# A change to a kernel

A Trainium2 kernel in Tile for eight cores. Each change is traced through the code before it is run; then its result is given, and at the end why.

## The inputs

From the reference program:

~~~python
kernel_name = 'mk_prb_d2_jaxref_r8_20e143'
~~~

The reference program's inputs, by name, type and shape, before any split over the cores:

~~~text
L0_attn_x: bfloat16 [16, 512, 128]
L0_attn_W_kv_down: bfloat16 [128, 128]
L0_attn_W_k_up: bfloat16 [128, 128]
L0_attn_W_v_up: bfloat16 [128, 128]
L0_attn_W_q: bfloat16 [128, 128]
L0_attn_W_q_rope: bfloat16 [128, 32]
L0_attn_W_k_rope: bfloat16 [128, 32]
L0_attn_W_o: bfloat16 [128, 128]
L0_ffn_norm_gamma: bfloat16 [128]
L0_ffn_slot_norm_gamma: bfloat16 [128]
L0_ffn_slot_embeds: bfloat16 [8, 64, 128]
L0_ffn_w1: bfloat16 [8, 128, 512]
L0_ffn_b1: bfloat16 [8, 512]
L0_ffn_w2: bfloat16 [8, 512, 128]
L0_ffn_b2: bfloat16 [8, 128]
L1_attn_w_kv_down: bfloat16 [128, 128]
L1_attn_w_kv_up: bfloat16 [128, 2048]
L1_attn_w_q: bfloat16 [128, 1024]
L1_attn_w_out: bfloat16 [1024, 128]
L1_ffn_gate_w: bfloat16 [16, 128]
L1_ffn_expert_bias: bfloat16 [16]
L1_ffn_w_gate: bfloat16 [16, 128, 128]
L1_ffn_w_up: bfloat16 [16, 128, 128]
L1_ffn_w_down: bfloat16 [16, 128, 128]
L1_ffn_shared_gate_w: bfloat16 [128, 128]
L1_ffn_shared_up_w: bfloat16 [128, 128]
L1_ffn_shared_down_w: bfloat16 [128, 128]
~~~

## The kernel

This version passes the check below.

~~~python
import numpy as np
import concourse.bass as bass
import concourse.tile as tile
from concourse import mybir
F32 = mybir.dt.float32
F16 = mybir.dt.float16
BF16 = mybir.dt.bfloat16
ALU = mybir.AluOpType
ACT = mybir.ActivationFunctionType
AX = mybir.AxisListType
def input_shard_spec():
    return {"L0_attn_x": (("core_a", "core_b", "hbm"), None, None)}
def _consts():
    import ml_dtypes
    p = np.arange(128)
    c = {}
    c["ident"] = np.eye(128)
    elo = np.zeros((128, 128)); ehi = np.zeros((128, 128))
    elo[p, p % 64] = 1; ehi[p, 64 + p % 64] = 1
    c["elo"] = elo; c["ehi"] = ehi
    r = (p % 64)[:, None]
    col = np.arange(64)[None, :]
    ehi[p % 64 == 63, 0:64] = 1; ehi[p % 64 == 63, 127] = 0
    c["mt"] = np.where((col > r) | (r == 63), -1e30, 0.0)
    slo = np.zeros((128, 128)); shi = np.zeros((128, 128))
    slo[p, p % 64] = 1; slo[p % 64 == 0, 64:] = 1; slo[p % 64 == 0, 0] = 0
    shi[p, 64 + p % 64] = 1
    c["slo"] = slo; c["shi"] = shi
    c["tt"] = np.where((r > col), -1e30, 0.0)
    c["tt0"] = np.where((r > col) | (r == 0), -1e30, 0.0)
    c["m0"] = np.where(col > r, -1e30, 0.0)
    sel = np.zeros((128, 4, 128))
    for i in range(4):
        sel[2 * i, i] = 1; sel[8 + 2 * i, i] = 1
        sel[64 + 2 * i + 1, i] = 1; sel[72 + 2 * i + 1, i] = 1
    c["sel"] = sel.reshape(128, 512)
    place = np.zeros((128, 4, 128))
    for s in range(4):
        for i in range(32):
            place[32 * s + i, s, i] = 1
    c["place"] = place.reshape(128, 512)
    esel = np.zeros((128, 512))
    for e in range(8):
        esel[e, 64 * e:64 * e + 64] = 1
    c["esel"] = esel
    offs, arrs, o = {}, [], 0
    for k, v in c.items():
        offs[k] = (o, v.shape[1]); arrs.append(v); o += v.shape[1]
    bf = np.concatenate(arrs, 1).astype(ml_dtypes.bfloat16)
    km = np.zeros((128, 12), np.float32)
    km[0:32] = 1
    for i in range(12):
        km[32 + 8 * i:40 + 8 * i, i] = 1
    inv = 1.0 / 10000.0 ** (np.arange(0, 32, 2, dtype=np.float32) / 32)
    fr = np.outer(np.arange(512, dtype=np.float32), inv).astype(np.float32)
    cs = np.cos(fr).T.astype(np.float32)
    sn = np.sin(fr).T.astype(np.float32)
    cos32 = np.concatenate([cs, cs], 0); sin32 = np.concatenate([-sn, sn], 0)
    cs16 = np.concatenate([np.tile(cos32, (4, 1)), np.tile(sin32, (4, 1))], 1).astype(np.float16)
    return bf, offs, cs16, km
def kernel(tc, ins, outs):
    from contextlib import ExitStack
    nc = tc.nc
    with ExitStack() as es:
        es.enter_context(nc.allow_low_precision(reason="fp16 intermediates"))
        k = Kernel()
        k.nc, k.tc = nc, tc
        k.I = {n: v[:] for n, v in ins.items()}
        k.out = outs[0][:]
        k.wp = es.enter_context(tc.sbuf_pool(name="w", bufs=1))
        k.sp = es.enter_context(tc.sbuf_pool(name="s", bufs=2))
        k.pp = es.enter_context(tc.sbuf_pool(name="pt", bufs=3))
        k.st_pool = es.enter_context(tc.psum_pool(name="st", bufs=2))
        k.g_pool = es.enter_context(tc.psum_pool(name="g", bufs=1))
        k.run()
SHARED = {"q10": "eet0", "q11": "eet1", "k10": "ee0", "k11": "ee1", "v10": "rawgu", "y10": "hT", "de": "hT", "vy11": "w12",
          "x1": "wkvu", "ln20xl": "ln10xl", "ln21xl": "ln10xr", "rawd": "yT1", "mine": "zz0", "every0": "eet0", "every1": "eet1", "wTd": "zz1"}
class Kernel:
    def W(self, shape, dt, name):
        return self.wp.tile(shape, dt, name=name, tag=SHARED.get(name, name))
    def G(self, shape=None, dt=F32, name=None):
        acc = (name or "").startswith("acc")
        return self.g_pool.tile(shape or [128, 512], dt, name=name or "g", tag="acc" if acc else "s", bufs=1 if acc else 3)
    def heat(self, tile, n, start=False):
        for _ in range(n):
            self.mm(tile[:, 288:512], self.ones16[:], self.hot[:], start, False)
    def S(self, shape, dt, name, bufs=None):
        return self.sp.tile(shape, dt, name=name, tag=name, bufs=bufs)
    def mm(self, o, l, r, start=True, stop=True):
        return self.nc.tensor.matmul(o, lhsT=l, rhs=r, start=start, stop=stop, skip_group_check=True)
    def copy(self, eng, o, i, mul=None):
        nc = self.nc
        if eng is nc.scalar:
            nc.scalar.copy(o, i) if mul is None else nc.scalar.mul(o, i, mul)
        else:
            eng.tensor_copy(o, i) if mul is None else eng.tensor_scalar(o, i, mul, None, ALU.mult)
    def C(self, k):
        o, n = self.offs[k]
        return self.cb[:, o:o + n]
    def pow_(self, o, i, n, half):
        self.last_pow = self.nc.gpsimd.tensor_tensor(o, i, self.powc[:, 8:8 + n] if half else self.powc[:, 0:n], ALU.pow)
    def transposes(self, srcs, o_psum, dt):
        for j, s in enumerate(srcs):
            self.nc.tensor.transpose(o_psum[:, j, :], s, self.id16[:] if dt == F16 else self.C("ident"))
    def load(self, name, shape, src, eng=None, dt=BF16):
        t = self.W(shape, dt, name)
        (eng or self.nc.sync).dma_start(out=t[:], in_=src)
        return t
    def const_loads(self):
        nc, W = self.nc, self.W
        bfc, self.offs, cs16, km = _consts()
        self.bf_d = nc.inline_tensor(bfc, name="cbf")
        self.cs_d = nc.inline_tensor(cs16, name="ccs")
        self.km_d = nc.inline_tensor(km, name="ckm")
        self.id16 = W([128, 128], F16, "id16")
        self.ones16 = W([128, 128], F16, "ones16")
        self.powc = W([128, 16], F32, "powc")
        nc.vector.memset(self.powc[:, 0:8], -0.5)
        nc.vector.memset(self.powc[:, 8:16], 0.5)
        nc.vector.memset(self.ones16[:], 1.0)
        self.hot = W([128, 224], F16, "hot")
        nc.gpsimd.memset(self.hot[:], 0.5)
        self.heat(self.G(name="accheat"), 60, True)
        self.hls = [W([128, 4, 128], BF16, f"hl{j}") for j in range(2)]
        for h in self.hls:
            nc.gpsimd.memset(h[:], 0.0)
    def loads(self):
        nc, I, W, load = self.nc, self.I, self.W, self.load
        P = nc.gpsimd
        self.xt = load("xt", [128, 2, 4, 128], I["L0_attn_x"].rearrange("b (p t) d -> p b t d", t=4))
        self.cb = W([128, self.bf_d.shape[1]], BF16, "cb")
        nc.scalar.dma_start(out=self.cb[:], in_=self.bf_d[:])
        self.wkd = load("wkd", [128, 128], I["L0_attn_W_kv_down"])
        self.wku = load("wku", [128, 128], I["L0_attn_W_k_up"], nc.scalar)
        self.wkr = load("wkr", [128, 32], I["L0_attn_W_k_rope"])
        self.wqr = load("wqr", [128, 32], I["L0_attn_W_q_rope"])
        self.wq0 = load("wq0", [128, 128], I["L0_attn_W_q"])
        self.wvu = load("wvu", [128, 128], I["L0_attn_W_v_up"])
        self.cs = load("cs", [128, 1024], self.cs_d[:], None, F16)
        self.kmc = load("kmc", [128, 12], self.km_d[:], None, F32)
        self.slot = load("slot", [128, 4, 128], I["L0_ffn_slot_embeds"].rearrange("e s d -> (e s) d").rearrange("(t p) d -> p t d", p=128))
        self.gam = W([128, 2], BF16, "gam")
        nc.sync.dma_start(out=self.gam[:, 0:1], in_=I["L0_ffn_norm_gamma"].unsqueeze(1))
        nc.sync.dma_start(out=self.gam[:, 1:2], in_=I["L0_ffn_slot_norm_gamma"].unsqueeze(1))
        self.b1p = W([128, 512], BF16, "b1p")
        P.memset(self.b1p[:], 0.0)
        self.gwr = W([128, 128], BF16, "gwr")
        P.memset(self.gwr[:], 0.0)
        nc.sync.dma_start(out=self.b1p[0:8, :], in_=I["L0_ffn_b1"])
        self.w12 = W([128, 8192], BF16, "w12")
        self.w1 = self.w12[:, 0:4096].rearrange("p (e h) -> p e h", e=8)
        self.w2 = self.w12[:, 4096:8192].rearrange("p (e d) -> p e d", d=128)
        nc.sync.dma_start(out=self.w1, in_=I["L0_ffn_w1"].rearrange("e d h -> d e h"))
        nc.sync.dma_start(out=self.w2, in_=I["L0_ffn_w2"].rearrange("e (c p) d -> p (e c) d", p=128))
        self.b2bc = W([128, 4, 128], BF16, "b2bc")
        b2v = I["L0_ffn_b2"].rearrange("(j a) d -> a j d", a=2)
        for a in range(2):
            nc.sync.dma_start(out=self.b2bc[64 * a:64 * a + 64], in_=b2v[a].partition_broadcast(64))
        self.wo0 = load("wo0", [128, 128], I["L0_attn_W_o"])
        self.wkd1 = load("wkd1", [128, 128], I["L1_attn_w_kv_down"])
        self.wkvu = load("wkvu", [128, 2048], I["L1_attn_w_kv_up"])
        self.wq1 = load("wq1", [128, 1024], I["L1_attn_w_q"])
        nc.sync.dma_start(out=self.gwr[0:16, :], in_=I["L1_ffn_gate_w"])
        self.ebias = W([128, 16], BF16, "ebias")
        nc.sync.dma_start(out=self.ebias[:], in_=I["L1_ffn_expert_bias"].partition_broadcast(128))
        self.raw = {}
        for nm, k, sk in (("g", "w_gate", "shared_gate_w"), ("u", "w_up", "shared_up_w"), ("d", "w_down", "shared_down_w")):
            if nm == "g":
                rawgu = W([128, 2, 17, 128], BF16, "rawgu")
            t = W([128, 17, 128], BF16, "rawd") if nm == "d" else rawgu[:, "gu".index(nm)]
            nc.sync.dma_start(out=t[:, 0:16, :], in_=I["L1_ffn_" + k].rearrange("e i d -> i e d"))
            nc.sync.dma_start(out=t[:, 16, :], in_=I["L1_ffn_" + sk])
            self.raw[nm] = t
        self.wo1 = load("wo1", [128, 8, 128], I["L1_attn_w_out"].rearrange("(c p) d -> p c d", p=128))
    def prep_l0(self):
        nc, W, G, mm = self.nc, self.W, self.G, self.mm
        V, P = nc.vector, nc.gpsimd
        V.tensor_copy(self.id16[:], self.C("ident"))
        gp = G([128, 1, 128], BF16)
        self.transposes([self.wkd[:]], gp, BF16)
        wkT = W([128, 128], BF16, "wkT")
        V.tensor_copy(wkT[:], gp[:, 0, :])
        rsw = W([128, 4, 32], BF16, "rsw")
        for src, o in ((self.wqr, 0), (self.wkr, 2)):
            P.tensor_copy(rsw[:, o, :], src[:])
            P.tensor_copy(rsw[:, o + 1, 0:16], src[:, 16:32])
            P.tensor_copy(rsw[:, o + 1, 16:32], src[:, 0:16])
        g0 = G()
        mm(g0[:, 0:128], wkT[:], self.wku[:])
        mm(g0[:, 256:320], wkT[:], rsw[:, 2:4, :].rearrange("p a b -> p (a b)"))
        mm(g0[:, 128:256], wkT[:], self.wvu[:])
        self.wzq = W([128, 2, 128], F16, "wzq")
        self.wzk = W([128, 2, 128], F16, "wzk")
        V.memset(self.wzq[:], 0.0)
        V.memset(self.wzk[:], 0.0)
        wr = self.wr = W([128, 2, 2, 32], F16, "wr")
        for ab in range(2):
            P.tensor_copy(wr[:, ab, 0, :], rsw[:, ab, :])
        V.tensor_copy(wr[:, :, 1, :], g0[:, 256:320].rearrange("p (a r) -> p a r", a=2))
        P.tensor_copy(self.wzq[:, 0, 32:128], self.wq0[:, 0:96])
        P.tensor_copy(self.wzq[:, 1, 32:64], self.wq0[:, 96:128])
        V.tensor_copy(self.wzk[:, 0, 32:128], g0[:, 0:96])
        V.tensor_copy(self.wzk[:, 1, 32:64], g0[:, 96:128])
        self.wv0 = W([128, 128], F16, "wv0")
        V.tensor_copy(self.wv0[:], g0[:, 128:256])
    def prep_l1(self):
        nc, W, G, mm = self.nc, self.W, self.G, self.mm
        gp = G([128, 2, 128], BF16)
        self.transposes([self.wkd1[:], self.gwr[:]], gp, BF16)
        wkT1 = W([128, 2, 128], BF16, "wkT1")
        nc.vector.tensor_copy(wkT1[:], gp[:])
        self.gwT = wkT1[:, 1, 0:16]
        self.wkv = W([128, 2048], F16, "wkv")
        for j in range(4):
            yield
            g = G()
            mm(g[:], wkT1[:, 0, :], self.wkvu[:, 512 * j:512 * j + 512])
            nc.vector.tensor_copy(self.wkv[:, 512 * j:512 * j + 512], g[:])
    def prep_ffn(self, nm):
        G = self.G
        t = self.W([128, 17, 128], BF16, "wT" + nm)
        for c0 in range(0, 17, 8):
            n = min(8, 17 - c0)
            g = G([128, 8, 128], BF16)
            self.transposes([self.raw[nm][:, c0 + j, :] for j in range(n)], g, BF16)
            self.nc.vector.tensor_copy(t[:, c0:c0 + n, :], g[:, 0:n, :])
            self.wT[nm] = t
            yield
    def stats(self, mv, srcs):
        V = self.nc.vector
        for t, src in enumerate(srcs):
            stt = self.S([128, 6], F32, "bst", 4)
            V.bn_stats(stt[:], src)
            V.bn_aggr(mv[:, t, :], stt[:])
    def norm_in(self):
        nc, W = self.nc, self.W
        V, P, A = nc.vector, nc.gpsimd, nc.scalar
        mv = W([128, 8, 2], F32, "lmv")
        sq = W([128, 16], F32, "lsq")
        rstd = W([128, 8], F32, "lrstd")
        xl = W([128, 2, 4, 128], F16, "ln10xl")
        for b in range(2):
            bs = slice(4 * b, 4 * b + 4)
            self.stats(mv[:, bs], [self.xt[:, b, t, :] for t in range(4)])
            V.tensor_scalar(sq[:, bs], mv[:, bs, 1], 1e-5, None, ALU.add)
            A.activation(sq[:, bs], sq[:, bs], ACT.Sqrt)
            V.reciprocal(rstd[:, bs], sq[:, bs])
            for t in range(4):
                V.tensor_scalar(xl[:, b, t, :], self.xt[:, b, t, :], mv[:, 4 * b + t, 0:1], rstd[:, 4 * b + t:4 * b + t + 1], ALU.subtract, ALU.mult)
            self.xlT.append(self.transposed(xl[:, b], f"xlT{b}", A, True))
        A.activation(sq[:, 8:16], mv[:, :, 1], ACT.Sqrt, scale=128.0)
        n1 = W([128, 8], F32, "ln1")
        P.tensor_tensor(n1[:], sq[:, 8:16], rstd[:], ALU.mult)
        sc = W([128, 8], F32, "lsc")
        V.tensor_scalar(sc[:], n1[:], 1e-12, None, ALU.max)
        V.reciprocal(sc[:], sc[:])
        xr = W([128, 2, 4, 128], F16, "ln10xr")
        for b in range(2):
            for t in range(4):
                P.tensor_scalar(xr[:, b, t, :], xl[:, b, t, :], sc[:, 4 * b + t:4 * b + t + 1], float(128 ** 0.5), ALU.mult, ALU.mult)
        self.xr = [xr[:, b] for b in range(2)]
    def layernorm(self, src, pfx):
        nc, W = self.nc, self.W
        V = nc.vector
        mv = W([128, 4, 2], F32, pfx + "mv")
        self.stats(mv, [src[:, t, :] for t in range(4)])
        ve = W([128, 4], F32, pfx + "ve")
        V.tensor_scalar(ve[:], mv[:, :, 1], 1e-5, None, ALU.add)
        rstd = W([128, 4], F32, pfx + "rstd")
        self.pow_(rstd[:], ve[:], 4, False)
        xl = W([128, 4, 128], F16, pfx + "xl")
        for t in range(4):
            V.tensor_scalar(xl[:, t, :], src[:, t, :], mv[:, t, 0:1], rstd[:, t:t + 1], ALU.subtract, ALU.mult)
        return xl
    def transposed(self, src, name, eng, natural):
        g = self.G([128, 4, 128], F16)
        self.transposes([src[:, t, :] for t in range(4)], g, F16)
        o = self.W([128, 512], F16, name)
        if natural:
            self.copy(eng, o.rearrange("d (p t) -> d t p", t=4), g[:])
        else:
            self.copy(eng, o[:], g.rearrange("d t p -> d (t p)"))
        return o
    def slots_stats(self):
        nc, W = self.nc, self.W
        P, A = nc.gpsimd, nc.scalar
        smv = W([128, 4, 2], F32, "smv")
        self.stats(smv, [self.slot[:, t, :] for t in range(4)])
        sn2 = W([128, 4], F32, "sn2")
        P.tensor_tensor(sn2[:], smv[:, :, 0], smv[:, :, 0], ALU.mult)
        P.tensor_tensor(sn2[:], sn2[:], smv[:, :, 1], ALU.add)
        self.sni = W([128, 4], F32, "sni")
        last = A.activation(self.sni[:], sn2[:], ACT.Sqrt, scale=128.0)
        warm = W([128, 1], F32, "warm")
        self.after(A.activation(warm[:], self.powc[:, 0:1], ACT.Exp), last)
    def slots_norm(self):
        nc, W = self.nc, self.W
        V, P = nc.vector, nc.gpsimd
        sni = self.sni
        V.tensor_scalar(sni[:], sni[:], 1e-12, None, ALU.max)
        V.reciprocal(sni[:], sni[:])
        snh = W([128, 4, 128], F16, "snh")
        for t in range(4):
            V.tensor_scalar(snh[:, t, :], self.slot[:, t, :], sni[:, t:t + 1], None, ALU.mult)
        gamf = self.gamf = W([128, 2], F32, "gamf")
        V.tensor_copy(gamf[:], self.gam[:])
        gg = W([128, 1], F32, "gg")
        V.scalar_tensor_tensor(gg[:], gamf[:, 0:1], float(128 ** 0.5), gamf[:, 1:2], ALU.mult, ALU.mult)
        gsn = self.G([128, 4, 128], F16)
        self.transposes([snh[:, t, :] for t in range(4)], gsn, F16)
        self.snT = W([128, 512], F16, "snT")
        V.tensor_scalar(self.snT[:], gsn.rearrange("p t q -> p (t q)"), gg[:], None, ALU.mult)
    def rope(self):
        W, V = self.W, self.nc.vector
        gA, gB = self.G(), self.G()
        for b in range(2):
            for ab, g in ((0, gA), (1, gB)):
                self.mm(g[64 * b:64 * b + 64, :], self.wr[:, ab].rearrange("p a r -> p (a r)"), self.xlT[b][:])
        ra = W([128, 512], F16, "ra")
        rb = W([128, 512], F16, "rb")
        self.rp = W([128, 512], F16, "rope")
        V.tensor_tensor(ra[:], gA[:], self.cs[:, 0:512], ALU.mult)
        V.tensor_tensor(rb[:], gB[:], self.cs[:, 512:1024], ALU.mult)
        V.tensor_tensor(self.rp[:], ra[:], rb[:], ALU.add)
    def l0_proj(self, b):
        W, V, A, P, mm = self.W, self.nc.vector, self.nc.scalar, self.nc.gpsimd, self.mm
        zz = W([128, 2, 2, 512], F16, f"zz{b}")
        kms = []
        v = W([128, 4, 16, 9], F16, f"v0{b}")
        P.memset(v[:, :, :, 8:9], 1.0)
        self.pr[b] = (zz, kms, v)
        for z in range(2):
            for s, w in ((1, self.wzk), (0, self.wzq)):
                g = self.G()
                mm(g[:], w[:, z, :], self.xlT[b][:], True, False)
                mm(g[:], self.C("place")[:, 128 * (2 * b + s):128 * (2 * b + s) + 128], self.rp[:], False, True)
                self.copy(V if s or b else A, zz[:, z, s, :], g[:])
                yield
            for h in range(12 * z, 16 if z else 12):
                if h % 8 == 0:
                    kms.append(self.pp.tile([128, 8, 512], F16, name="km", tag="cbc", bufs=4))
                o, m = kms[h // 8][:, h % 8, :], self.kmc[:, h % 12:h % 12 + 1]
                if b and h % 2:
                    P.tensor_scalar(o, zz[:, z, 1, :], m, 0.0, ALU.mult, ALU.add)
                else:
                    V.tensor_scalar(o, zz[:, z, 1, :], m, None, ALU.mult)
                if h % 4 == 3:
                    yield
            if z == 0:
                g = self.G()
                for t in range(4):
                    mm(g[:, 128 * t:128 * t + 128], self.xlT[b][:, 128 * t:128 * t + 128], self.wv0[:])
                V.tensor_copy(v[:, :, :, 0:8], g.rearrange("p (t h d) -> p t h d", t=4, h=16))
                yield
    def att_max(self, M, q, k, i, half=True):
        mm, V, C = self.mm, self.nc.vector, self.C
        rows = [slice(0, 64), slice(64, 128)]
        for parts in (((3, 0),), ((2, 0),), ((1, 0), (0, 256))):
            gs = [self.G(name="S") for _ in rows]
            for qb, o in parts:
                n = 128 * (qb + 1)
                for a, g in enumerate(gs):
                    r = rows[a] if half else slice(0, 128)
                    mm(g[:, o:o + n], q[a][r, 128 * qb:128 * qb + 128], k[a][r, 0:n], o == 0, False)
            for sel, m, d in (("elo", "m0", 128), ("ehi", "mt", 64)):
                for g, r in zip(gs, rows):
                    for qb, o in parts:
                        e = o + 128 * (qb + 1) - d
                        mm(g[:, e:e + 64], C(sel)[r, :], C(m)[r, :], False, d == 64)
            for a, g in enumerate(gs):
                for qb, o in parts:
                    V.tensor_reduce(M[:, qb, 2 * i + a:2 * i + a + 1], g[:, o:o + 128 * (qb + 1)], AX.X, ALU.max, negate=True)
            yield
    def att_mT(self, M):
        P = self.nc.gpsimd
        self.hi = getattr(self, "hi", 0) + 1
        hl = self.hls[self.hi % 2]
        V = self.nc.vector
        V.tensor_copy(hl[:, :, 0:8], M[:])
        V.tensor_tensor(hl[:, :, 8:16], M[:], hl[:, :, 0:8], ALU.subtract)
        V.tensor_copy(hl[:, :, 64:80], hl[:, :, 0:16])
        g = self.G([128, 4, 128], BF16, name="gmT")
        self.transposes([hl[:, t, :] for t in range(4)], g, BF16)
        mT = self.S([128, 512], BF16, "mT")
        V.tensor_copy(mT[:], g.rearrange("p t q -> p (t q)"))
        return mT
    def att_exp(self, q, k, i, mT, scale, half=True):
        mm, C = self.mm, self.C
        dt = F16 if mT is not None else BF16
        pt = self.pp.tile([128, 2, 10, 128], dt, name="pt", tag="pt")
        rows = [slice(0, 64), slice(64, 128)]
        for base, parts in ((0, ((0, 0),)), (4, ((1, 0), (3, 384))), (8, ((2, 0),))):
            stp = self.st_pool.tile([128, 2, 512], F32, name="st", tag="st")
            sts = [stp[:, a, :] for a in range(2)]
            w = sum(512 - 128 * kb for kb, _ in parts)
            for kb, o in parts:
                n = 512 - 128 * kb
                for a, st in enumerate(sts):
                    r = rows[a] if half else slice(0, 128)
                    mm(st[:, o:o + n], k[a][r, 128 * kb:128 * kb + 128], q[a][r, 128 * kb:512], o == 0, mT is None)
            if mT is not None:
                for kb, o in parts:
                    n = 512 - 128 * kb
                    for st, r in zip(sts, rows):
                        mm(st[:, o:o + n], C("sel")[r, 128 * i:128 * i + 128], mT[r, 128 * kb:512], False, False)
                for sel, m, d in (("slo", "tt0", 0), ("shi", "tt", 64)):
                    for st, r in zip(sts, rows):
                        for kb, o in parts:
                            mm(st[:, o + d:o + d + 64], C(sel)[r, :], C(m)[r, :], False, d == 64)
            nb = w // 128
            ex = self.nc.scalar.activation(pt[:, :, base:base + nb, :], stp[:, :, 0:w].rearrange("p a (j q) -> p a j q", q=128), ACT.Exp, scale=scale)
            self.after(ex, *self.gelus)
            self.exps.append(ex)
            if mT is None:
                d = pt[:, :, base:base + nb:3, :] if nb == 4 and base else pt[:, :, base:base + 1, :]
                self.nc.gpsimd.affine_select(out=d, in_=d, pattern=[[0, 2], [0, d.shape[2]], [1, 128]],
                                             compare_op=ALU.is_ge, fill=0.0, base=0, channel_multiplier=-1)
            yield pt
    PB = (0, 4, 8, 7)
    def pv(self, o, pt, a, vt, h, first):
        for qb in range(4):
            for kb in range(qb + 1):
                self.mm(o[:, qb, :], pt[:, a, self.PB[kb] + qb - kb, :], vt[:, kb, h, :], first, qb == 3 and kb == 3)
                first = False
    def l0_attn(self, b, zz, kms, v, safe, z):
        if z == 0:
            self.ys[b] = self.W([128, 4, 16, 8], F16, f"y0{b}")
        y = self.ys[b]
        prev = None
        mT = None
        q = lambda i: [zz[:, (8 * z + 2 * i + a) // 12, 0, :] for a in range(2)]
        k = lambda i: [kms[z][:, 2 * i + a, :] for a in range(2)]
        if safe:
            M = self.S([128, 4, 8], F32, "M")
            for i in range(4):
                yield from self.att_max(M, q(i), k(i), i, False)
            mT = self.att_mT(M)
        for i in range(4):
            for c, pt in enumerate(self.att_exp(q(i), k(i), i, mT, float(40 ** -0.5), False)):
                if prev and c < 2:
                    self.l0_pv(b, y, v, prev, c)
                yield
            prev = (pt, z, i)
        for a in range(2):
            self.l0_pv(b, y, v, prev, a)
            yield
    def l0_pv(self, b, y, v, prev, a):
        V = self.nc.vector
        pt, z, i = prev
        if i == 0 and a == 0:
            self.acc0 = self.G(name="acc0")
        acc = self.acc0[:, 0:288].rearrange("p (t h d) -> p t h d", t=4, h=8)
        self.pv(acc[:, :, 2 * i + a, :], pt, a, v, 8 * z + 2 * i + a, i == 0 and a == 0)
        if i == 3 and a == 1:
            rc = self.RC[:, 2 * b + z]
            V.reciprocal(rc, acc[:, :, :, 8:9])
            V.tensor_tensor(y[:, :, 8 * z:8 * z + 8, :], acc[:, :, :, 0:8], rc.to_broadcast([128, 4, 8, 8]), ALU.mult)
    def moe_side(self, b, side):
        mm, V, A = self.mm, self.nc.vector, self.nc.scalar
        l, r = (self.snT, self.xrT[b]) if side == 0 else (self.xrT[b], self.snT)
        if side == 0 and b == 0:
            self.de = self.W([128, 2, 4, 512], F16, "de")
        if side == 0:
            self.ee[b] = self.W([128, 2, 4, 512], F16, f"ee{b}")
        e = self.de[:, b] if side == 0 else self.W([128, 4, 512], F16, f"eet{b}")
        st = self.S([128, 4, 2], F32, "mst", 4)
        dg = self.S([128, 4, 128], F16, "mdg", 2)
        for k in range(4):
            g = self.G()
            mm(g[:], l[:, 128 * k:128 * k + 128], r[:])
            V.tensor_reduce(st[:, k, 0:1], g[:], AX.X, ALU.max, negate=True)
            self.exps.append(A.activation(e[:, k, :], g[:], ACT.Exp, bias=st[:, k, 0:1], accum_out=st[:, k, 1:2]))
            yield
        yield "half"
        V.reciprocal(st[:, :, 1], st[:, :, 1])
        for k in range(4):
            V.tensor_scalar(dg[:, k, :], self.id16[:], st[:, k, 1:2], None, ALU.mult)
        yield
        for t in range(4):
            g = self.G()
            for k in range(4):
                mm(g[:, 128 * k:128 * k + 128], e[:, k, 128 * t:128 * t + 128], dg[:, k, :], k == 0, k == 3)
            self.copy(A if t % 2 and side == 0 else V, self.ee[b][:, side, t, :], g[:])
            yield
        if side == 0:
            gs = self.G()
            for t in range(4):
                mm(gs[:], self.xr[b][:, t, :], self.ee[b][:, 0, t, :], t == 0, t == 3)
            V.tensor_scalar(self.slT[:, b, :], gs[:], self.gamf[:, 0:1], None, ALU.mult)
            yield
    def moe_h(self, b):
        for c in range(4):
            g = self.G()
            self.mm(g[:], self.b1p[:, 128 * c:128 * c + 128], self.C("esel"), True, False)
            for e in range(8):
                self.mm(g[:, 64 * e:64 * e + 64], self.w1[:, e, 128 * c:128 * c + 128], self.slT[:, b, 64 * e:64 * e + 64], False, e == 7)
            ge = self.nc.scalar.activation(self.hT[:, c, b, :], g[:], ACT.Gelu)
            if not self.gelus:
                self.pre = list(self.exps)
            self.after(ge, *self.pre)
            self.gelus.append(ge)
            yield
    def moe_eo(self, b):
        g = self.G([128, 4, 128])
        for a in range(2):
            for j in range(4):
                e = 2 * j + a
                yield
                for c in range(4):
                    self.mm(g[64 * a:64 * a + 64, j, :], self.hT[:, c, b, 64 * e:64 * e + 64], self.w2[:, 4 * e + c, :], c == 0, c == 3)
        self.nc.vector.tensor_tensor(self.eo[:, b], g[:], self.b2bc[:], ALU.add)
    def l0_out(self, b):
        V, mm = self.nc.vector, self.mm
        y, e2, x1 = self.ys[b], self.ee[b][:, 1], self.x1
        g = self.G([128, 4, 128], F16)
        self.transposes([y[:, t].rearrange("p h d -> p (h d)") for t in range(4)], g, F16)
        yT = self.W([128, 512], F16, f"yT0{b}")
        V.tensor_copy(yT[:], g.rearrange("d t p -> d (t p)"))
        yTs = yT.rearrange("d (p t) -> d t p", t=4)
        yield
        g = self.G([128, 4, 128])
        for t in range(4):
            for j in range(4):
                mm(g[:, t, :], e2[:, j, 128 * t:128 * t + 128], self.eo[:, b, j, :], t == 0 and j == 0, False)
            mm(g[:, t, :], yTs[:, t, :], self.wo0[:], False, t == 3)
        V.tensor_tensor(x1[:, b], self.xt[:, b], g[:], ALU.add)
        yield
    def ln2(self, b):
        l = self.layernorm(self.x1[:, b], f"ln2{b}")
        yield
        g = self.G([128, 4, 128], F16)
        self.transposes([l[:, t, :] for t in range(4)], g, F16)
        self.nc.vector.tensor_copy(self.xn1T[:, b].rearrange("d (p t) -> d t p", t=4), g[:])
        yield
    def routing(self, b):
        nc, S = self.nc, self.S
        V, A, P = nc.vector, nc.scalar, nc.gpsimd
        xs = self.xn1T[:, b].rearrange("d (p t) -> d t p", t=4)
        g = self.G([128, 4, 16])
        for t in range(4):
            self.mm(g[:, t, :], xs[:, t, :], self.gwT)
        s = S([128, 4, 16], F32, "rs")
        self.after(A.activation(s[:], g[:], ACT.Exp, scale=-1.0), *self.gelus[-1:])
        V.tensor_scalar(s[:], s[:], 1.0, None, ALU.add)
        V.reciprocal(s[:], s[:])
        se = S([128, 4, 16], F32, "rse")
        V.tensor_tensor(se[:], s[:], self.ebias[:].unsqueeze(1).to_broadcast([128, 4, 16]), ALU.add)
        mr = S([128, 4, 16], F32, "rmr")
        for t in range(4):
            m8 = S([128, 8], F32, "m8")
            V.max(m8[:], se[:, t, :])
            V.match_replace(mr[:, t, :], m8[:], se[:, t, :], -1e30)
        V.tensor_tensor(mr[:], mr[:], se[:], ALU.not_equal)
        V.tensor_tensor(s[:], s[:], mr[:], ALU.mult)
        sm = S([128, 4], F32, "rsm")
        V.tensor_reduce(sm[:], s[:], AX.X, ALU.add)
        V.reciprocal(sm[:], sm[:])
        cw = S([128, 4, 16], F16, "rcw")
        V.scalar_tensor_tensor(cw[:], s[:], 2.826, sm[:].unsqueeze(2).to_broadcast([128, 4, 16]), ALU.mult, ALU.mult)
        yield
        gt = self.G([128, 4, 128], F16)
        for t in range(4):
            nc.tensor.transpose(gt[0:16, t, :], cw[:, t, :], self.id16[:])
        cT = S([16, 512], F16, "rcT")
        V.tensor_copy(cT.rearrange("e (p t) -> e t p", t=4), gt[0:16])
        nc.sync.dma_start(out=self.cd[b], in_=cT[:])
        yield
    def scale_inputs(self, b, hh):
        nc = self.nc
        t = self.xc[b][hh] = self.pp.tile([128, 8, 512], F16, name="cbc", tag="cbc", bufs=4)
        nc.sync.dma_start(out=t[:], in_=self.cd[b][8 * hh:8 * hh + 8, :].partition_broadcast(128))
        for e in range(8):
            self.after(nc.gpsimd.tensor_tensor(t[:, e, :], t[:, e, :], self.xn1T[:, b], ALU.mult), self.last_pow)
            yield
    def l1_alloc(self, b):
        W = self.W
        q = W([128, 8, 512], F16, f"q1{b}")
        k = W([128, 8, 512], F16, f"k1{b}")
        if b == 0:
            v = W([128, 4, 16, 65], F16, "v10")
            y = W([128, 4, 16, 64], F16, "y10")
        else:
            vy = W([128, 8256], F16, "vy11")
            v = vy[:, 0:4160].rearrange("p (t h d) -> p t h d", t=4, h=16)
            y = vy[:, 4160:8256].rearrange("p (t h d) -> p t h d", t=4, h=16)
        self.nc.gpsimd.memset(v[:, :, :, 64:65], 1.0)
        self.qkvy[b] = (q, k, v, y)
    def l1_qk(self, b, p0, p1):
        mm, V, A = self.mm, self.nc.vector, self.nc.scalar
        x = self.xn1T[:, b]
        q, k, v, y = self.qkvy[b]
        for p in range(p0, p1):
            g = self.G()
            mm(g[:], self.wq1[:, 128 * p:128 * p + 128], x)
            self.copy(A, q[:, p, :], g[:], 0.125)
            g = self.G()
            mm(g[:], self.wkv[:, 128 * p:128 * p + 128], x)
            self.copy(V if p % 2 or b == 0 else A, k[:, p, :], g[:])
            yield
    def l1_v(self, b):
        mm, V, A = self.mm, self.nc.vector, self.nc.scalar
        x = self.xn1T[:, b]
        q, k, v, y = self.qkvy[b]
        for t in range(4):
            for hh in range(2):
                g = self.G()
                mm(g[:], x[:, 128 * t:128 * t + 128], self.wkv[:, 1024 + 512 * hh:1536 + 512 * hh])
                self.copy(V if hh or (t % 2 and b == 0) else A, v[:, t, 8 * hh:8 * hh + 8, 0:64], g.rearrange("p (h d) -> p h d", d=64))
            if t == 3:
                self.vs.add(b)
            yield
    def l1_max(self, b, p0, p1):
        q, k, v, y = self.qkvy[b]
        M = self.S([128, 4, 8], F32, "M")
        if p1 - p0 < 4:
            self.nc.gpsimd.memset(M[:], 0.0)
        for p in range(p0, p1):
            yield from self.att_max(M, [q[:, p, :]] * 2, [k[:, p, :]] * 2, p - p0)
            self.l1_mT()
        self.pendM = (M, b, p0, p1)
    def l1_mT(self):
        if self.pendM:
            M, b, p0, p1 = self.pendM
            self.pendM = None
            with self.prio(600):
                mT = self.att_mT(M)
            for p in range(p0, p1):
                self.mTs[b, p] = (mT, p - p0)
    def l1_exp(self, b):
        for p in range(8):
            while (b, p) not in self.mTs or (p and b not in self.vs):
                yield
            q, k, v, y = self.qkvy[b]
            mT, i = self.mTs[b, p]
            for c, pt in enumerate(self.att_exp([q[:, p, :]] * 2, [k[:, p, :]] * 2, i, mT, 1.0)):
                if self.prev and c < 2:
                    self.l1_pv(c)
                yield
            self.prev = (pt, b, p)
    def l1_pv(self, a):
        V, A = self.nc.vector, self.nc.scalar
        pt, b, p = self.prev
        q, k, v, y = self.qkvy[b]
        h = 2 * p + a
        acc = self.G([128, 4, 65], name="acc")
        self.pv(acc, pt, a, v, h, True)
        rc = self.S([128, 4, 1], F32, "rc1", 4)
        V.reciprocal(rc[:], acc[:, :, 64:65])
        if (b == 0 or p < 3) and (a or p % 2):
            for t in range(4):
                A.activation(y[:, t, h, :], acc[:, t, 0:64], ACT.Copy, scale=rc[:, t, :])
        else:
            V.tensor_tensor(y[:, :, h, :], acc[:, :, 0:64], rc[:].to_broadcast([128, 4, 64]), ALU.mult)
    def l1_out(self, b):
        nc, mm = self.nc, self.mm
        y = self.qkvy[b][3].rearrange("p t h d -> p t (h d)")
        yT = self.W([128, 8, 512], F16, "yT1")
        for t in range(4):
            g = self.G([128, 8, 128], F16)
            self.transposes([y[:, t, 128 * c:128 * c + 128] for c in range(8)], g, F16)
            self.copy(nc.scalar if t % 2 else nc.vector, yT[:, :, 128 * t:128 * t + 128], g[:])
            yield
        go = self.G([128, 4, 128])
        yield
        yTs = yT.rearrange("d c (p t) -> d c t p", t=4)
        for t in range(4):
            for c in range(8):
                mm(go[:, t, :], yTs[:, c, t, :], self.wo1[:, c, :], c == 0, c == 7)
            yield
        nc.vector.tensor_tensor(self.x1[:, b], self.x1[:, b], go[:], ALU.add)
    def ffn(self, b):
        mm, V, A = self.mm, self.nc.vector, self.nc.scalar
        x = self.xn1T[:, b]
        acc = self.G([128, 4, 128], name="accf")
        def down(e, h):
            hs = h.rearrange("i (p t) -> i t p", t=4)
            for t in range(4):
                mm(acc[:, t, :], hs[:, t, :], self.wT["d"][:, e, :], e == 0 and t == 0, e == 16)
        pend = []
        for e in range(17):
            if e % 3 < 2:
                st = self.st_pool.tile([128, 2, 512], F32, name="stf", tag="st")
                gt, ut = st[:, 0, :], st[:, 1, :]
            else:
                gt, ut = self.G(name="fg")[:], self.G(name="fu")[:]
            mm(gt, self.wT["g"][:, e, :], x)
            mm(ut, self.wT["u"][:, e, :], self.xc[b][e // 8][:, e % 8, :] if e < 16 else x)
            sg = self.S([128, 512], F16, "sg", 2)
            si = A.activation(sg[:], gt, ACT.Silu)
            self.after(si, *self.exps[-8:])
            h = self.S([128, 512], F16, "hf", 3)
            V.tensor_tensor(h[:], sg[:], ut, ALU.mult)
            pend.append((e, h))
            if len(pend) > 2:
                down(*pend.pop(0))
            yield
        for a in pend:
            down(*a)
        V.tensor_tensor(self.mine[:, b], acc[:], self.x1[:, b], ALU.add)
        yield
    def stage_a(self, safe):
        nc, W = self.nc, self.W
        self.loads()
        self.xl, self.xr, self.xlT, self.xrT = [], [], [], []
        self.exps, self.gelus = [], []
        self.ys, self.ee, self.qkvy, self.mTs = {}, {}, {}, {}
        self.pr, self.mx = {}, {}
        self.prep_l0()
        self.norm_in()
        self.slots_stats()
        self.rope()
        weave, seq = self.weave, self.seq
        weave((self.l0_proj(0), 1))
        self.slots_norm()
        for b in range(2):
            self.xrT.append(self.transposed(self.xr[b], f"xrT{b}", nc.vector, False))
        self.slT = W([128, 2, 512], F16, "slT")
        self.eo = W([128, 2, 4, 128], F16, "eo")
        def l0_both(b):
            for z in range(2):
                yield from self.l0_attn(b, *self.pr[b], safe, z)
        D0, D1, E0, E1 = [self.moe_side(b, s) for s in range(2) for b in range(2)]
        def half(g):
            for x in g:
                if x == "half":
                    return
                yield
        weave((seq(half(D0), half(D1), D0, half(E0), D1, half(E1)), 2, 200), (l0_both(0), 3), (seq(self.prep_l1(), self.prep_ffn("g"), self.prep_ffn("u")), 1))
        weave((self.l0_proj(1), 1))
        self.hT = W([128, 4, 2, 512], F16, "hT")
        with self.prio(300):
            weave((self.moe_h(0), 1))
        with self.prio(600):
            weave((self.moe_h(1), 1))
            weave((seq(self.moe_eo(0), self.moe_eo(1)), 3), (seq(E0, E1), 1))
        self.x1 = W([128, 2, 4, 128], F32, "x1")
        self.prev, self.pendM, self.vs = None, None, set()
        def chain(b):
            yield from self.l0_out(b)
            yield from self.ln2(b)
            self.l1_alloc(b)
        def scaled(b):
            self.xc[b] = []
            for hh in range(2):
                self.xc[b].append(None)
                yield from self.scale_inputs(b, hh)
        weave((l0_both(1), 2), (seq(chain(0), self.l1_qk(0, 0, 8), self.l1_v(0)), 2, 400))
        qk, mx = self.l1_qk, self.l1_max
        c1, r0, r1 = chain(1), self.routing(0), self.routing(1)
        def some(g, n):
            for _ in range(n):
                with self.prio(1000):
                    next(g, None)
                yield
        def mix(a, b):
            live = [a, b]
            while live:
                for g in list(live):
                    with self.prio(500 if g is b else 0):
                        done = next(g, "end") == "end"
                    if done:
                        live.remove(g)
                    else:
                        yield
        def flush():
            self.l1_mT()
            yield
        weave((mx(0, 0, 2), 1))
        weave((seq(self.l1_exp(0), self.l1_exp(1)), 1),
              (seq(mx(0, 2, 4), some(c1, 2), mx(0, 4, 6), some(c1, 9), some(r0, 1), mix(mx(0, 6, 8), qk(1, 0, 2)), some(r0, 9),
                   mix(mx(1, 0, 2), seq(self.l1_v(1), qk(1, 2, 4))), mix(mx(1, 2, 4), qk(1, 4, 6)), some(r1, 1), mix(mx(1, 4, 6), qk(1, 6, 8)), some(r1, 9),
                   mix(mx(1, 6, 8), self.prep_ffn("d")), flush(), self.l1_out(0)), 1))
        weave((scaled(0), 1))
        weave((scaled(1), 1))
        for a in range(2):
            self.l1_pv(a)
    def weave(self, *specs):
        live = [[sp[0], sp[1], sp[2] if len(sp) > 2 else 0] for sp in specs]
        while live:
            for e in list(live):
                if e[1] < 0:
                    e[1] = e[1] + 1 or 1
                    continue
                for _ in range(e[1]):
                    with self.prio(e[2]):
                        done = next(e[0], "end") == "end"
                    if done:
                        live.remove(e)
                        break
    def prio(self, n):
        from contextlib import nullcontext
        return self.tc.high_priority(offset=n) if n else nullcontext()
    def after(self, inst, *firsts):
        for f in firsts:
            self.tc.add_manual_dep(inst.ins, f.ins.name, mybir.DependencyInfo(mybir.DependencyClass.NoSync, mybir.DependencyReason.DATA), reason="ACT table")
    @staticmethod
    def seq(*gens):
        for g in gens:
            yield from g
    @staticmethod
    def call(*fs):
        for f, *a in fs:
            f(*a)
            yield
    def check_flag(self):
        W, V = self.W, self.nc.vector
        mx = W([128, 2], F32, "flmx")
        rcv = self.RC.rearrange("p a t h o -> p (a t h o)")
        V.tensor_reduce(mx[:, 0:1], rcv, AX.X, ALU.max)
        V.tensor_reduce(mx[:, 1:2], rcv, AX.X, ALU.min)
        V.tensor_scalar(mx[:, 0:1], mx[:, 0:1], 1e30, None, ALU.is_lt)
        V.tensor_scalar(mx[:, 1:2], mx[:, 1:2], 1e-30, None, ALU.is_gt)
        ok = W([128, 1], F16, "flok")
        V.tensor_tensor(ok[:], mx[:, 0:1], mx[:, 1:2], ALU.mult)
        g = self.G([128, 1])
        self.mm(g[0:1, :], self.ones16[:, 0:1], ok[:])
        fl = W([1, 1], mybir.dt.int32, "flag")
        V.tensor_scalar(fl[:], g[0:1, :], FLAG_AT, None, ALU.is_lt)
        return fl
    def run(self):
        nc, tc, W = self.nc, self.tc, self.W
        self.const_loads()
        self.wT, self.xc = {}, {}
        self.RC = W([128, 4, 4, 8, 1], F32, "RC")
        self.xn1T = W([128, 2, 512], F16, "xn1T")
        self.cd = [nc.dram_tensor(f"cd{b}", [16, 512], F16)[:] for b in range(2)]
        self.stage_a(False)
        self.mine = W([128, 2, 4, 128], BF16, "mine")
        self.weave((self.ffn(0), 1), (self.l1_out(1), 1))
        self.weave((self.ffn(1), 1))
        ev = [W([128, 8, 512], BF16, f"every{b}") for b in range(2)]
        with tc.collective(replica_groups=[list(range(8))], shared_outs=[e[:] for e in ev], sems=2) as cc:
            for b in range(2):
                cc.remote_dma_broadcast_einops(ev[b][:], self.mine[:, b].rearrange("p t d -> p (t d)"), remote_sem=cc.sems[b], repeat="R p f -> S p R f")
            for b in range(2):
                cc.wait_inc(cc.sems[b], 16, acquire=[ev[b][:]])
                nc.sync.dma_start(out=self.out.rearrange("(r c) (p t) d -> c p r (t d)", c=2, t=4)[b], in_=ev[b][:])
FLAG_AT = 127.5
~~~

## The check

Each version is built for the chip and then run in the instruction-level simulator with its race detector on. The run must end, and the outputs must be finite and agree with the reference within bounds. A version can fail by a data race, a semaphore race, a deadlock, NaN or inf, wrong values, a read of memory that it has not written, or a refusal by the build. The simulator fills memory that was never written with NaN and refuses most reads of bytes that still belong to an earlier tile. Tile gives a tile its slot at its first write; tiles of one tag take their slots in the order in which the code first writes them, while other ready work may be reordered; a deadlock over slots is found when the kernel is built.

## Change 1, to the kernel above

~~~diff
--- before.py
+++ after.py
@@ -74,7 +74,7 @@
         k.g_pool = es.enter_context(tc.psum_pool(name="g", bufs=1))
         k.run()
 SHARED = {"q10": "eet0", "q11": "eet1", "k10": "ee0", "k11": "ee1", "v10": "rawgu", "y10": "hT", "de": "hT", "vy11": "w12",
-          "x1": "wkvu", "ln20xl": "ln10xl", "ln21xl": "ln10xr", "rawd": "yT1", "mine": "zz0", "every0": "eet0", "every1": "eet1", "wTd": "zz1"}
+          "x1": "wkvu", "ln20xl": "ln10xl", "ln21xl": "ln10xr", "rawd": "yT1", "every0": "eet0", "every1": "eet1", "wTd": "zz1", "yT00": "snT", "yT01": "xrT0"}
 class Kernel:
     def W(self, shape, dt, name):
         return self.wp.tile(shape, dt, name=name, tag=SHARED.get(name, name))
@@ -767,7 +767,7 @@
             yield
         weave((mx(0, 0, 2), 1))
         weave((seq(self.l1_exp(0), self.l1_exp(1)), 1),
-              (seq(mx(0, 2, 4), some(c1, 2), mx(0, 4, 6), some(c1, 9), some(r0, 1), mix(mx(0, 6, 8), qk(1, 0, 2)), some(r0, 9),
+              (seq(mx(0, 2, 4), some(c1, 2), mx(0, 4, 6), some(c1, 9), self.check_flag(safe), some(r0, 1), mix(mx(0, 6, 8), qk(1, 0, 2)), some(r0, 9),
                    mix(mx(1, 0, 2), seq(self.l1_v(1), qk(1, 2, 4))), mix(mx(1, 2, 4), qk(1, 4, 6)), some(r1, 1), mix(mx(1, 4, 6), qk(1, 6, 8)), some(r1, 9),
                    mix(mx(1, 6, 8), self.prep_ffn("d")), flush(), self.l1_out(0)), 1))
         weave((scaled(0), 1))
@@ -802,7 +802,9 @@
         for f, *a in fs:
             f(*a)
             yield
-    def check_flag(self):
+    def check_flag(self, safe):
+        if safe:
+            return
         W, V = self.W, self.nc.vector
         mx = W([128, 2], F32, "flmx")
         rcv = self.RC.rearrange("p a t h o -> p (a t h o)")
@@ -812,11 +814,16 @@
         V.tensor_scalar(mx[:, 1:2], mx[:, 1:2], 1e-30, None, ALU.is_gt)
         ok = W([128, 1], F16, "flok")
         V.tensor_tensor(ok[:], mx[:, 0:1], mx[:, 1:2], ALU.mult)
+        yield
         g = self.G([128, 1])
         self.mm(g[0:1, :], self.ones16[:, 0:1], ok[:])
-        fl = W([1, 1], mybir.dt.int32, "flag")
+        fl = self.flag = W([1, 1], mybir.dt.int32, "flag")
         V.tensor_scalar(fl[:], g[0:1, :], FLAG_AT, None, ALU.is_lt)
-        return fl
+        yield
+    def all_stages(self, safe):
+        self.stage_a(safe)
+        self.weave((self.ffn(0), 1), (self.l1_out(1), 1))
+        self.weave((self.ffn(1), 1))
     def run(self):
         nc, tc, W = self.nc, self.tc, self.W
         self.const_loads()
@@ -824,10 +831,11 @@
         self.RC = W([128, 4, 4, 8, 1], F32, "RC")
         self.xn1T = W([128, 2, 512], F16, "xn1T")
         self.cd = [nc.dram_tensor(f"cd{b}", [16, 512], F16)[:] for b in range(2)]
-        self.stage_a(False)
         self.mine = W([128, 2, 4, 128], BF16, "mine")
-        self.weave((self.ffn(0), 1), (self.l1_out(1), 1))
-        self.weave((self.ffn(1), 1))
+        self.all_stages(False)
+        rv = nc.values_load(self.flag[0:1, 0:1], min_val=0, max_val=1)
+        with tc.If(rv):
+            self.all_stages(True)
         ev = [W([128, 8, 512], BF16, f"every{b}") for b in range(2)]
         with tc.collective(replica_groups=[list(range(8))], shared_outs=[e[:] for e in ev], sems=2) as cc:
             for b in range(2):
~~~

### Trace

1. Hunks in order.
 - SHARED: `"mine": "zz0"` goes; `"yT00": "snT"` and `"yT01": "xrT0"` come in.
 - The long `weave` gains `self.check_flag(safe)` after `some(c1, 9)`.
 - `check_flag` becomes a generator with an early return. It touches `RC`, `flmx`, `flok`, one PSUM "s" tile and `flag`, kept as `self.flag`.
 - `all_stages` wraps stage_a and both ffn calls.
 - `run` allocates `mine` first, runs all stages unsafe, loads the flag into a register and runs all stages again under `tc.If(rv)` with safe set.

2. Does `yT00` overwrite a live `snT`? `snT` is [128, 512] F16, 1024 bytes, and so is `yT0{b}`. `snT` is read in `moe_side` by the first phase of D0, D1, E0, E1. Every first phase is over at the weave that holds `half(E1)`. `yT00` is first written in `l0_out(0)`, in the later weave with `l0_both(1)`. Tag order is snT, yT00, and in the branch snT', yT00'. `yT00` is last read by the `wo0` matmuls of `l0_out(0)`, before snT'.

3. `xrT0` is read by D0 and E0 only, both traced by then. `yT01` is written in c1, inside the long weave. Nothing that frees `xrT0` waits for `yT01`, so no slot cycle arises here.

4. `mine` now has its own tag. It is a [128, 2, 4, 128] BF16 tile, 2048 bytes, allocated once. `ffn(b)` writes `self.mine[:, b]` for b = 0 and 1 in the unsafe run, so both halves hold data whether or not the branch runs. Had it stayed on `zz0`, zz0' in the branch would have collided with it.

5. Space changes by +2048 for mine, −2048 for the two yT0 tags, and three small tiles of 32 bytes each after padding: +96. The total is near the limit, so it is added up, per partition.
 - Constants, weights and loads through `wo1` (with w12 sized by vy11 at 16512, rawgu 8704, the rawd/yT1 tag 8192, wkvu/x1 4096): 58752.
 - wkT through wv0, wkT1 and wkv: 6656, giving 65408. wTg and wTu 8704, zz1 with wTd 4352, zz0 4096: 82560.
 - Norm tiles, xlT, snh, gamma pieces and snT: 8800, giving 91360. ra, rb, rope 3072; v00, v01 2304; xrT 2048; slT 2048; eo 2048: 102880.
 - hT 8192, ee 16384, eet 16384, y0 2048, RC 512, xn1T 2048, mine 2048, flags 96: 150592.
 - Pool s: 13824. Pool pt: 3 × 5120 + 4 × 8192 = 48128. Total 212544.
 The Trainium skill's SBUF page gives about 208 KiB usable, 212992 bytes. It fits by a few hundred bytes.

6. Is all of `RC` written before `check_flag` reads it? `l0_pv` writes `self.RC[:, 2 * b + z]` at i = 3, a = 1. Indices 0 and 1 come from `l0_both(0)`, 2 and 3 from `l0_both(1)`, whose weave has ended before the long weave begins. The reduce covers 4·4·8 = 128 values per partition, all written.

7. Operand legality in `check_flag`. The reductions are SBUF on VectorE along the free dim. `ok` is F16, and `ones16[:, 0:1]` was memset to 1.0. The matmul gives a [1, 1] sum in PSUM, default start set. VectorE reads that one PSUM input and writes int32 to SBUF, which the PSUM page's access table permits. With 128 good partitions 128 < 127.5 is false, so the flag is 0; one bad partition gives 127 and flag 1. The PSUM tile is written, read and freed within one step, so the three "s" slots gain no long holder.

8. Who writes `self.flag` before `values_load`? The unsafe call passes `safe` False, so the generator runs to its end inside `seq`. Tile orders the load behind the write. In the branch, `check_flag(True)` returns at once and yields nothing; `seq` moves on. `stage_a` has `safe` as its parameter, so the name resolves.

9. Does second tracing carry stale state? `stage_a` resets exps, gelus, ys, ee, qkvy, mTs, pr, xlT and xrT, and later prev, pendM and vs. `self.wT` and `self.xc` persist, but `prep_ffn` and `scaled` overwrite each key before `ffn` reads it. `last_pow` is renewed by the branch's own `layernorm` before `scale_inputs` uses it. `pre` is retaken since gelus is empty. No manual dependency therefore crosses into the branch.

10. Slots inside the branch: for eet0 the order is eet0, q10, eet0', q10', every0; for hT it is de, hT, y10, de', hT', y10'; for yT1 it is rawd, yT1, yT1, rawd', and so on. Each earlier tile's last reader is traced before the branch. Tiles crossing it (`id16`, `powc`, `hls`, `RC`, `xn1T`, `mine`) are not reallocated. `kms` and `xc` cycle through four cbc slots: four, then four, then the same again.

11. Safe L0 path. Does `att_max` with half False match shapes? `q(i)` yields two [128, 512] views, `k(i)` the masked keys, and `M` column 2i + a runs 0 to 7. `att_mT` makes hi and lo rows; `hls` columns outside those stay at zero from the single memset. `att_exp` adds −max before the scaled Exp, and the masks replace `affine_select`. Each part holds two "s" tiles, reduced before its yield, leaving the third slot for the woven moe work. `M` and `mT` keep their shapes, so no tag grows.

12. Could cores that differ in the branch break the exchange? The collective stands after the branch on every core and no remote work lies inside it. Its own handling of peers' readiness is not in the printed lines. `cd[b]` is rewritten in the branch only after the first run's DMA reads, which Tile tracks as it does the first write and read.

13. `tc.If(rv)` takes the bare 0/1 value instead of a comparison. Whether a bare value is accepted is not settled by the printed lines; it is the main residual doubt, along with the margin of a few hundred bytes.

14. Weighing: no fault was found in ordering, tags, state or shapes. The riskiest new access is the collective's read of `mine` after a branch that reuses nearly every other tag; it is closed by the separate `W([128, 2, 4, 128], BF16, "mine")` allocated before the stages, with both halves written in the unconditional run. The forecast is a pass, with build refusal as the likeliest alternative.

Verdict before the run: it passes the check (chance of passing: 75 in 100).

### Result

The version passed the check.

## Why change 1 passed

A near version read memory that it had not written, or went out of bounds:

~~~text
concourse.bass_interp.WorkerFailure: Worker process crashed during simulation: 1 (exit code 1), 2 (exit code 1), 3 (exit code 1), 4 (exit code 1), 5 (exit code 1), 6 (exit code 1), 7 (exit code 1), 8 (exit code 1)
Worker 1 raised RuntimeError: Attempt to read data for sbuf tensor wTg_4417 (id: 326) accessed memory that's potentially conflicting with
- wTg_681 (line 80, id: 99)
~~~

From that version to this one:

~~~diff
--- before.py
+++ after.py
@@ -75,5 +75,5 @@
         k.run()
 SHARED = {"q10": "eet0", "q11": "eet1", "k10": "ee0", "k11": "ee1", "v10": "rawgu", "y10": "hT", "de": "hT", "vy11": "w12",
-          "x1": "wkvu", "ln20xl": "ln10xl", "ln21xl": "ln10xr", "rawd": "yT1", "mine": "zz0", "every0": "eet0", "every1": "eet1", "wTd": "zz1"}
+          "x1": "wkvu", "ln20xl": "ln10xl", "ln21xl": "ln10xr", "rawd": "yT1", "every0": "eet0", "every1": "eet1", "wTd": "zz1", "yT00": "snT", "yT01": "xrT0"}
 class Kernel:
     def W(self, shape, dt, name):
@@ -821,4 +821,8 @@
         V.tensor_scalar(fl[:], g[0:1, :], FLAG_AT, None, ALU.is_lt)
         yield
+    def all_stages(self, safe):
+        self.stage_a(safe)
+        self.weave((self.ffn(0), 1), (self.l1_out(1), 1))
+        self.weave((self.ffn(1), 1))
     def run(self):
         nc, tc, W = self.nc, self.tc, self.W
@@ -828,11 +832,9 @@
         self.xn1T = W([128, 2, 512], F16, "xn1T")
         self.cd = [nc.dram_tensor(f"cd{b}", [16, 512], F16)[:] for b in range(2)]
-        self.stage_a(False)
+        self.mine = W([128, 2, 4, 128], BF16, "mine")
+        self.all_stages(False)
         rv = nc.values_load(self.flag[0:1, 0:1], min_val=0, max_val=1)
         with tc.If(rv):
-            self.stage_a(True)
-        self.mine = W([128, 2, 4, 128], BF16, "mine")
-        self.weave((self.ffn(0), 1), (self.l1_out(1), 1))
-        self.weave((self.ffn(1), 1))
+            self.all_stages(True)
         ev = [W([128, 8, 512], BF16, f"every{b}") for b in range(2)]
         with tc.collective(replica_groups=[list(range(8))], shared_outs=[e[:] for e in ev], sems=2) as cc:
~~~

The danger is a tile first written inside `with tc.If(rv):` and read after the join. In the near version only `self.stage_a(True)` stood in the arm, and `ffn` followed it. Tracing the arm rebinds `self.wT["g"]` to the arm's tile, so `ffn` read `wTg_4417`. The message says those bytes conflict with `wTg_681`, the unconditional run's tile of the same tag. Likely the flag was 0, the arm was skipped, and the slot still belonged to `wTg_681`.

Here `all_stages` holds `stage_a` and both `ffn` weaves, so every reader of `self.wT`, `self.xc` and `self.x1` stands beside its own writer. Of the stages' results only `mine` crosses the join. It is allocated once before `self.all_stages(False)`, and that run writes both halves, so either path leaves it owned and filled. In the starting kernel there was no arm.

`mine` also left tag `zz0`, which the arm writes again, and `"yT00": "snT"` with `"yT01": "xrT0"` gives back the 2048 bytes it takes. Without that sharing the trace's sum would be 214592 bytes against about 208 KiB (not run).

The rule that a read must not meet another tile's bytes comes from the message and the stated check; the rebinding comes from the code.

On a chip. No chip run of this version is shown, and a pass in the simulator leaves that open.

The trace in hindsight. The forecast was right. Step 14 decided it: `mine` has its own allocation before the stages, and the unconditional run writes both halves. Step 9 adds that `self.wT` and `self.xc` are overwritten "before `ffn` reads it". The near version rebinds them before `ffn` too; here that is safe because `ffn` also stands in the arm.



The space sum recounts to 212544 bytes with a few hundred to spare, and the build accepted it. The pass settles step 13's doubt that a bare `rv` might be refused, and step 12's open point as far as the simulator checks it. If the flag was 0, as is likely, the arm's bodies in steps 9 to 11 were built but not run.

To carry over. When traced stages are repeated under a runtime `If`, list each of their tiles that is read after the join: it should be allocated and written before the arm, and Python attributes rebound inside the arm should have their readers inside it too.
